# A change to a kernel

A Trainium2 kernel in raw Bass. Each change is traced through the code before it is run; then its result is given, and at the end why.

## The inputs

From the reference program:

~~~python
kernel_name = 'mk_decoder_preln_d1_seqx_r4_9ea7c8'
~~~

The reference program's inputs, by name, type and shape:

~~~text
x: float32 [4, 512, 512]
ctx_1024: float32 [4, 512, 256]
L0_attn_w_qkv: float32 [768, 512]
L0_attn_b_qkv: float32 [768]
L0_attn_w_out: float32 [512, 512]
L0_attn_b_out: float32 [512]
L0_xattn_in_proj_w: float32 [512, 256]
L0_xattn_conv_w: float32 [512, 4]
L0_xattn_conv_b: float32 [512]
L0_xattn_x_proj_w: float32 [48, 512]
L0_xattn_dt_proj_w: float32 [512, 16]
L0_xattn_dt_proj_b: float32 [512]
L0_xattn_A_log: float32 [512, 16]
L0_xattn_D: float32 [512]
L0_ffn_wq: float32 [512, 2048]
L0_ffn_bq: float32 [2048]
L0_ffn_wk: float32 [512, 2048]
L0_ffn_bk: float32 [2048]
L0_ffn_wv: float32 [512, 2048]
L0_ffn_bv: float32 [2048]
L0_ffn_wo: float32 [2048, 512]
L0_ffn_bo: float32 [512]
L0_ffn_ln1_w: float32 [512]
L0_ffn_ln1_b: float32 [512]
L0_ffn_ln2_w: float32 [512]
L0_ffn_ln2_b: float32 [512]
L0_ffn_w_gate: float32 [512, 4]
L0_ffn_we1: float32 [4, 512, 512]
L0_ffn_be1: float32 [4, 512]
L0_ffn_we2: float32 [4, 512, 512]
L0_ffn_be2: float32 [4, 512]
~~~

## The kernel

This version passes the check below. Parts that the changes do not touch are left out, as marked.

~~~python
from contextlib import ExitStack
import concourse.bass as bass
from concourse import mybir
F32 = mybir.dt.float32
BF16 = mybir.dt.bfloat16
ACT = mybir.ActivationFunctionType
ALU = mybir.AluOpType
AX = mybir.AxisListType
P = 128
B, S, D = 4, 512, 512
T = S // P
KC = D // P
# ... lines 13 to 15 left out
QC = H1 // HPC
# ... lines 17 to 22 left out
DM, DI, DS, DR, DC = 256, 512, 16, 16, 4
EC = DI // P
# ... lines 25 to 27 left out
H2, HD2 = 16, 128
G2 = 4
SCALE2 = 1.0 / float(HD2) ** 0.5
NEXP = 4
# ... lines 32 to 41 left out
def chunk_order():
# ... lines 43 to 51 left out
    for e in range(NEXP):
        if e + 1 < NEXP:
# ... lines 54 to 57 left out
CHUNK_AT = {(k, i): n for n, (k, i, _) in enumerate(CHUNKS)}
CHUNK_ROW = {"v": 0, "qk": 4, "wo": 12, "w1": 16, "w2": 20}
SPLIT_IN_STEP = {s: [n for n, c in enumerate(CHUNKS)
                     if n >= NPAIR and c[0] in ("v", "qk", "wo") and min(c[2], H2 + 1) - 2 == s]
                 for s in range(H2 + 2)}
_moe = [n for n, c in enumerate(CHUNKS) if c[0] in ("w1", "w2")]
# ... lines 64 to 70 stand in the diff
JCOLS = JC + JLAG
A_OUT1 = A_MAX + QC * A_CH
A_GATE = A_OUT1 + T
# ... lines 74 to 90 left out
        _n += 1
A_HT3 = _n
A_LOGITS = A_HT3 + KC
# ... lines 94 to 99 stand in the diff
for _s in range(H2 + 2 + NEXP):
    _k = 2 if _s >= H2 + 2 or len(ring_a_units(_s)) > T + 2 else 1
    _k = min(_k, NUNIT - _n - (2 * NEXP if _s < H2 + 2 else 0))
    SCAN_BESIDE.append(list(range(_n, _n + _k)))
    _n += _k
# ... lines 105 to 111 stand in the diff
 router_in router_exp comb hm_hi hm_lo x_added dve_own act_own""".split()
class Count:
    def __init__(self, sem):
        self.sem, self.n = sem, 0
    def one(self):
        self.n += 1
        return self.sem, 1
    def now(self):
        return self.sem, self.n
def build(nc, x, ctx_t, w_qkv, w_out, in_w, xp_w, dt_w, params, bias_rows, be2, chunks, ident, causal,
          rope, out):
    with ExitStack() as ctx:
        def sb(name, shape, dt=F32):
            return ctx.enter_context(nc.sbuf_tensor(name, shape, dt))
        s_ = {n: ctx.enter_context(nc.semaphore(n)) for n in SEMS}
# ... lines 127 to 146 left out
        xt = sb("xt", [P, T, D])
        hid = sb("hid", [P, T, D])
        ys = sb("ys", [P, EC, S])
        ht = sb("ht", [P, 2, KC, S], BF16)
        bst = sb("bst", [P, T, 6])
        bmv = sb("bmv", [P, T, 2])
        rs = sb("rs", [P, 2, T])
# ... lines 154 to 180 left out
        xn = pf
# ... lines 182 to 208 left out
        h1f, _ = carve(pt0, [KC, S])
        hm, at = carve(vp0, [2, 2, KC, S], BF16)
        gf, _ = carve(at, [KC, S])
        h2f = gf
# ... lines 213 to 231 left out
        def bank_a_at(n):
            return PS[:, n % 2] if n < A_HT2 else PS[:, (0, 1, 6)[(n - A_HT2) % 3]]
# ... lines 234 to 247 left out
        for src, dst in ((w_qkv, wqkv), (w_out, wout), (in_w, inw)):
# ... lines 249 to 254 left out
        with nc.Block() as block:
# ... lines 256 to 268 left out
            def _(dve):
                for i, (st, _, hi, lo) in enumerate(stages):
                    dve.wait_ge(s_["act_own"], i + 1)
                    nc.vector.tensor_tensor(lo, st, hi, ALU.subtract).then_inc(s_["dve_own"], 1)
                dve.wait_ge(s_["act_own"], len(stages) + 3)
                nc.vector.tensor_scalar(nega[:], nega[:], -1.0, None, ALU.mult).then_inc(s_["dve_own"], 1)
# ... lines 275 to 279 left out
        def run(b, main, ssm, split=False):
            ring = NPAIR if split else NRING
            scans = [] if ssm is None else SCAN_BESIDE if main else SCAN_ALONE
# ... lines 283 to 289 stand in the diff
            B_EXP = B_SC2 + 2 * H2
            with nc.Block() as block:
                def chunk_free(eng, n):
                    kind, i, _ = CHUNKS[n]
                    if kind == "v":
                        eng.wait_ge(s_["a_full"], A_AT["v", i, T - 1] + 1)
                    elif kind == "qk":
                        eng.wait_ge(s_["a_full"], A_AT["qk", 2 * i + 1, 1] + 1)
                    elif kind == "wo":
                        eng.wait_ge(s_["a_full"], A_AT["wo", i, T - 1] + 1)
# ... lines 300 to 306 stand in the diff
                    else:
                        eng.wait_ge(s_[f"pair_in{n % NRING}"], 16 * (n // NRING + 1))
                @block.sync
                def _(sp):
                    def store_pair(n):
                        sp.dma_start(pair_d[n], pair[:, n % NPAIR]).then_inc(s_[f"pair_out{n % NPAIR}"], 16)
                    def load_chunk(n):
                        if not split:
                            if n >= NRING:
                                chunk_free(sp, n - NRING)
                            sp.dma_start(pair[:, n % NRING], pair_d[n]).then_inc(s_[f"pair_in{n % NRING}"], 16)
                            return
                        if n >= NRAW:
                            sp.wait_ge(s_["ch_lo"], n - NRAW + 1)
# ... lines 321 to 367 left out
                    if ssm is not None:
                        sp.wait_ge(s_["b_free"], B_SSM + EC + 1)
                        sp.dma_start(xd_d, xd[DR:DR + 2 * DS]).then_inc(s_["xd_out"], 16)
                    if main:
                        for n in range(ring, len(CHUNKS)):
                            load_chunk(n)
                            if n - ring == CHUNK_AT["wo", 3]:
                                sp.wait_ge(s_["a_free"], A_HT3)
                                sp.dma_start(be2s[0:NEXP], be2).then_inc(s_["be2_in"], 16)
                            if n - ring == CHUNK_AT["w1", 0] and after is not None:
                                sp.wait_ge(s_["x_added"], T)
                                sp.dma_start(xt[:], x[after]).then_inc(s_["x_in"], 16)
                        if split:
                            sp.wait_ge(s_["ch_lo"], len(CHUNKS))
                            for n in range(len(CHUNKS) - NRAW, len(CHUNKS)):
                                store_pair(n)
# ... lines 384 to 390 stand in the diff
                def _(pe):
                    A, Bn = Count(s_["a_full"]), Count(s_["b_full"])
                    def bank_a():
                        if A.n >= 2:
                            pe.wait_ge(s_["a_free"], a_before(A.n))
                        return bank_a_at(A.n)
                    def bank_b():
                        if Bn.n >= 2:
                            pe.wait_ge(s_["b_free"], Bn.n - 1)
                        return bank_b_at(Bn.n)
# ... lines 401 to 408 stand in the diff
                            last.then_inc(*A.one())
                    def feat(k, t=None):
# ... lines 411 to 418 stand in the diff
                                last = pe3(dst, lambda q: wqkv[:, q, k, P * m:P * (m + 1)], feat(k),
                                           k == 0, k == KC - 1)
                            last.then_inc(*Bn.one())
                            if m == QC:
# ... lines 423 to 427 left out
                                last.then_inc(*A.one())
# ... lines 429 to 460 left out
                        for j in range(JCOLS + T * G1 + 1):
                            n = j - JCOLS
                            rows = list(range(JROWS * j, JROWS * (j + 1))) if j < JC * QC else []
# ... lines 464 to 480 left out
                    def in_project():
                        pe.wait_ge(s_["cx_lo"], 1)
                        for e in range(EC):
# ... lines 484 to 487 left out
                            last.then_inc(*Bn.one())
                    def x_project():
                        dst = bank_b()[:, 0]
                        pe.wait_ge(s_["u_done"], EC)
                        for e in range(EC):
                            last = nc.tensor.matmul(dst[0:DR + 2 * DS], xpw[:, e], us[:, e],
                                                    start=e == 0, stop=e == EC - 1)
                        last.then_inc(*Bn.one())
                    def dt_project(e):
                        dst = bank_b()[:, 0]
                        pe.wait_ge(s_["b_free"], B_SSM + EC + 1)
                        pe.wait_ge(s_["dtw_in"], 16)
                        nc.tensor.matmul(dst, dtw[0:DR, P * e:P * (e + 1)], xd[0:DR],
# ... lines 501 to 507 stand in the diff
                            pe.wait_ge(s_["ot_in"], 16 * 4 * R1)
                            for k in range(KC):
                                last = pe3(dst, lambda q: ot[:, q, k, P * t:P * (t + 1)],
# ... lines 511 to 517 stand in the diff
                            dst = bank_a()
                            pe.wait_ge(s_["gated"], EC)
                            for e in range(EC):
                                last = nc.tensor.transpose(dst[:, P * e:P * (e + 1)],
# ... lines 522 to 529 stand in the diff
                        g = s // G2
                        if s == 0:
                            pe.wait_ge(s_["ht_lo"], KC)
                        if s % G2 == 0:
                            n = CHUNK_AT["v", g]
                            chunk_there(pe, n)
                            for t in range(T):
                                dst = bank_a()
                                for k in range(KC):
                                    last = pe3(dst, feat(k, t), lambda q: pair[:, n % ring, q, D * k:D * (k + 1)],
                                               k == 0, k == KC - 1)
                                last.then_inc(*A.one())
# ... lines 542 to 622 left out
                    def expert_out(e):
# ... lines 624 to 626 left out
                        for t in range(T):
                            dst = bank_a()
                            for i in range(KC):
                                last = pe3(dst, lambda q: hm[:, e % 2, q, i, P * t:P * (t + 1)],
                                           lambda q: pair[:, n % ring, q, D * i:D * (i + 1)],
                                           i == 0, i == KC - 1)
                            last.then_inc(*A.one())
# ... lines 634 to 636 left out
                    for t in range(T):
                        last = nc.tensor.transpose(dst[0:NEXP, P * t:P * (t + 1)], gt[:, 7, t], identf[:])
                    last.then_inc(*A.one())
                    pe.wait_ge(s_["be2_in"], 16)
                    for t in range(T):
                        dst = bank_a()
                        pe.wait_ge(s_["a_free"], A_COMB + 1)
                        nc.tensor.matmul(dst, combt[0:NEXP, t], be2s[0:NEXP], start=True,
                                         stop=True).then_inc(*A.one())
# ... lines 646 to 653 stand in the diff
                    def inv_root(stats, w=1):
                        act.wait_ge(s_["ln_stats"], stats)
                        nc.scalar.activation(ra[:, 0:w], vv[:, 0:w], ACT.Ln).then_inc(*own.one())
                        act.wait_ge(*own.now())
                        nc.scalar.activation(rs[:, 0:w], ra[:, 0:w], ACT.Exp, scale=-0.5).then_inc(s_["ln_guess"], 1)
                    def pad_in(e):
# ... lines 660 to 664 left out
                        nc.scalar.activation(xpad[:, e % 2, DC - 1:DC - 1 + S], src[:, 0],
                                             ACT.Copy).then_inc(*Bf.one())
                    def silu(e):
                        act.wait_ge(s_["conv_done"], e + 1)
                        nc.scalar.activation(us[:, e], acc[:, e % 2], ACT.Silu).then_inc(s_["u_done"], 1)
                    def softplus(e):
# ... lines 671 to 675 left out
                        nc.scalar.activation(spt[:, k, 2], src[:, 0], ACT.Relu, bias=col("dt_b", e)).then_inc(*Bf.one())
                        act.wait_ge(*own.now())
# ... lines 678 to 683 stand in the diff
                            chunk_free(act, n - NPAIR)
                            act.wait_ge(s_[f"pair_out{n % NPAIR}"], 16 * (n // NPAIR))
                        nc.scalar.activation(pair[:, n % NPAIR, 0], raw[:, n % NRAW], ACT.Copy).then_inc(s_["ch_hi"], 1)
# ... lines 687 to 689 left out
                    if not main:
                        inv_root(STATS_AFTER)
                        act.wait_ge(s_["ctx_in"], 16)
                        nc.scalar.activation(cx[:, 0], cxf, ACT.Copy).then_inc(s_["cx_hi"], 1)
# ... lines 694 to 702 stand in the diff
                                act.wait_ge(s_["q_parts"], i - 1)
                                act.wait_ge(s_["stk_out"], 16 * (i - 1))
                            nc.scalar.activation(qf[:, i % 2], src[:, 0], ACT.Identity,
                                                 bias=col("bq1", i - 1) if i else col("bk1", 0)).then_inc(*Bf.one())
                            act.wait_ge(*Bf.now())
                            nc.scalar.activation(qpt[:, i % 2, 0], qf[:, i % 2], ACT.Copy).then_inc(s_["q_part"], 1)
                            act.wait_ge(s_["q_rest"], i + 1)
                            nc.scalar.activation(qpt[:, i % 2, 1], qres[:, i % 2], ACT.Copy).then_inc(s_["q_part"], 1)
                        for n in range(NPAIR if split else 0):
                            chunk_hi(n)
                        def out_hi(g):
                            act.wait_ge(s_["o_free_norm"], g + 1)
                            nc.scalar.activation(onp[:, g, 0], on[:, g % 2], ACT.Copy).then_inc(s_["on_hi"], 1)
                        for g in range(G1):
# ... lines 717 to 725 left out
                            if g == 0 and ssm is not None:
                                act.wait_ge(s_["ctx_in"], 16)
                                nc.scalar.activation(cx[:, 0], cxf, ACT.Copy).then_inc(s_["cx_hi"], 1)
                        if ssm is not None:
# ... lines 730 to 732 left out
                    if ssm is not None:
                        silu(0)
                        for e in range(2, EC):
# ... lines 736 to 749 stand in the diff
                    if ssm is not None:
                        softplus(2)
                    if main:
                        for k in range(KC):
                            act.wait_ge(s_["a_free"], A_HT2 + k + 1)
                            nc.scalar.activation(ht[:, 0, k], h1f[:, k], ACT.Copy).then_inc(s_["ht_hi"], 1)
                    if ssm is not None:
# ... lines 757 to 784 left out
                    for s in range(H2 + 2):
# ... lines 786 to 820 left out
                        if s >= 2:
# ... lines 822 to 828 left out
                            if h >= G2 and h % G2 == 0:
                                act.wait_ge(s_["a_full"], A_AT["wo", h // G2 - 1, T - 1] + 1)
                            nc.scalar.activation(op[:, 0, h % G2], of, ACT.Copy).then_inc(s_["o_hi"], 1)
# ... lines 832 to 837 stand in the diff
                        act.wait_ge(s_["a_free"], A_HT3 + k + 1)
                        nc.scalar.activation(ht[:, 0, k], h2f[:, k], ACT.Copy).then_inc(s_["ht_hi"], 1)
# ... lines 840 to 842 left out
                    act.wait_ge(s_["a_full"], A_LOGITS + 1)
                    act.wait_ge(s_["ht_lo"], 2 * KC)
                    for e in range(NEXP):
                        for i in range(KC):
                            src = full_b()
                            if e:
                                act.wait_ge(s_["hm_lo"], KC * (e - 1) + i + 1)
# ... lines 850 to 856 stand in the diff
                            inv_root(STATS_AFTER)
# ... lines 858 to 863 stand in the diff
                def _(pool):
                    def chunk_lo(n):
                        pool.wait_ge(s_["ch_hi"], n + 1)
                        nc.gpsimd.tensor_tensor(pair[:, n % NPAIR, 1], raw[:, n % NRAW], pair[:, n % NPAIR, 0],
                                                ALU.subtract).then_inc(s_["ch_lo"], 1)
                    def add_bias(dst, o, rows):
                        if rows:
                            pool.wait_ge(s_["ln_rows"], rows)
                        for t in range(T):
                            nc.gpsimd.tensor_tensor(dst[:, t], dst[:, t], brow[:, o:o + D],
                                                    ALU.add).then_inc(s_["bias_in"], 1)
                    def features_lo(f32, n):
                        for k in range(KC):
                            pool.wait_ge(s_["ht_hi"], KC * n + k + 1)
                            nc.gpsimd.tensor_tensor(ht[:, 1, k], f32[:, k], ht[:, 0, k],
                                                    ALU.subtract).then_inc(s_["ht_lo"], 1)
                    if main:
# ... lines 881 to 884 left out
                        add_bias(xt, 0, 0)
                        for n in range(NPAIR if split else 0):
                            chunk_lo(n)
                    if ssm is not None:
                        pool.wait_ge(s_["cx_hi"], 1)
                        nc.gpsimd.tensor_tensor(cx[:, 1], cxf, cx[:, 0], ALU.subtract).then_inc(s_["cx_lo"], 1)
                    if main:
                        for g in range(G1):
# ... lines 893 to 900 stand in the diff
                        if i >= NU:
                            pool.wait_ge(s_["y_acc"], i - NU + 1)
                        y = ys[:, NE * u:NE * (u + 1)]
                        nc.gpsimd.tensor_tensor(y, y, bx[:, i % 2], ALU.add).then_inc(s_["y_acc"], 1)
                    def inputs(step):
                        for i in scans[step]:
# ... lines 907 to 910 left out
                            if i == 0:
                                pool.wait_ge(s_["du_done"], EC)
                                pool.wait_ge(s_["y_init"], EC)
# ... lines 914 to 919 left out
                    for s in range(H2 + 2):
# ... lines 921 to 923 left out
                        if s < H2:
                            for w in range(2):
                                pool.wait_ge(s_["rope_hi"], 2 * s + w + 1)
                                nc.gpsimd.tensor_tensor(qr[:, s % 2, w, 1], rp[:, w], qr[:, s % 2, w, 0],
                                                        ALU.subtract).then_inc(s_["rope_lo"], 1)
                        if s >= 2:
                            h = s - 2
                            pool.wait_ge(s_["o_hi"], h + 1)
                            nc.gpsimd.tensor_tensor(op[:, 1, h % G2], of, op[:, 0, h % G2],
                                                    ALU.subtract).then_inc(s_["o_lo"], 1)
                        for n in SPLIT_IN_STEP[s] if split else []:
                            chunk_lo(n)
                    if not main:
                        return
# ... lines 938 to 944 stand in the diff
                            nc.gpsimd.tensor_tensor(hm[:, e % 2, 1, i], gf[:, i], hm[:, e % 2, 0, i],
                                                    ALU.subtract).then_inc(s_["hm_lo"], 1)
# ... lines 947 to 949 left out
                    if ssm is not None:
# ... lines 951 to 953 left out
                def _(dve):
                    Af, own = Count(s_["a_free"]), Count(s_["dve_own"])
                    stats, rows = Count(s_["ln_stats"]), Count(s_["ln_rows"])
                    norms = [0]
# ... lines 958 to 966 stand in the diff
                        dve.wait_ge(*own.now())
                        nc.vector.tensor_scalar(vv[:, 0], bmv[:, :, 1], EPS, None, ALU.add).then_inc(*stats.one())
# ... lines 969 to 977 stand in the diff
                        nc.vector.tensor_tensor(rn[:, 0:w], vv[:, 0:w], rn[:, 0:w], ALU.mult).then_inc(*own.one())
                        dve.wait_ge(*own.now())
                        nc.vector.tensor_scalar(rn[:, 0:w], rn[:, 0:w], -0.5, 1.5, ALU.mult,
                                                ALU.add).then_inc(*own.one())
# ... lines 982 to 1001 stand in the diff
                            nc.vector.tensor_tensor(
                                vaug[:, t, :, 0:HD1], src[:, P * t:P * (t + 1)].rearrange("p (g d) -> p g d", d=HD1),
                                brow[:, 2 * D:2 * D + P].rearrange("p (g d) -> p g d", d=HD1),
                                ALU.add).then_inc(*sem)
                        for i in range(QC + 1):
# ... lines 1007 to 1009 left out
                            nc.vector.tensor_tensor(qres[:, i % 2], qf[:, i % 2], qpt[:, i % 2, 0],
                                                    ALU.subtract).then_inc(s_["q_rest"], 1)
                            dve.wait_ge(s_["q_part"], 2 * i + 2)
                            nc.vector.tensor_tensor(qpt[:, i % 2, 2], qres[:, i % 2], qpt[:, i % 2, 1],
                                                    ALU.subtract).then_inc(s_["q_parts"], 1)
# ... lines 1015 to 1060 left out
                    def conv(e):
# ... lines 1062 to 1065 left out
                        nc.vector.tensor_scalar(a, xpad[:, e % 2, 0:S], col("conv_w", DC * e), col("conv_b", e),
                                                ALU.mult, ALU.add).then_inc(*own.one())
                        for j in range(1, DC):
                            dve.wait_ge(*own.now())
                            sem = (s_["conv_done"], 1) if j == DC - 1 else own.one()
                            nc.vector.scalar_tensor_tensor(a, xpad[:, e % 2, j:j + S], col("conv_w", DC * e + j),
                                                           a, ALU.mult, ALU.add).then_inc(*sem)
                    def delta(e):
                        dve.wait_ge(s_["sp_log"], e + 1)
                        k = e % 2
                        nc.vector.tensor_tensor(dl[:, e], spt[:, k, 2], spt[:, k, 0],
                                                ALU.add).then_inc(s_["delta_done"], 1)
                        dve.wait_ge(s_["delta_done"], e + 1)
                        nc.vector.tensor_tensor(du[:, e], dl[:, e], us[:, e], ALU.mult).then_inc(s_["du_done"], 1)
# ... lines 1080 to 1087 stand in the diff
                        for e in range(EC):
                            conv(e)
# ... lines 1090 to 1122 stand in the diff
                            nc.vector.tensor_scalar(ys[:, e], us[:, e], col("ssm_d", e), None,
                                                    ALU.mult).then_inc(s_["y_init"], 1)
                        delta(3)
                    def scan(i):
                        s, u = divmod(i, NU)
                        k = i % 2
                        dve.wait_ge(s_["bx_done"], i + 1)
                        dve.wait_ge(s_["da_done"], NE * (i + 1))
                        flat = bx[:, k].rearrange("p e n -> p (e n)")
                        nc.vector.tensor_tensor_scan(flat, da[:, k].rearrange("p e n -> p (e n)"), flat, 0.0,
                                                     ALU.mult, ALU.add).then_inc(*own.one())
                        dve.wait_ge(*own.now())
                        dve.wait_ge(s_[f"c_in{s % 2}"], 16 * (s // 2 + 1))
                        nc.vector.tensor_tensor(bx[:, k], bx[:, k], cb[:, s % 2].unsqueeze(1).to_broadcast([P, NE, S]),
                                                ALU.mult).then_inc(s_["prod_done"], 1)
                        if main:
                            return
                        dve.wait_ge(s_["prod_done"], i + 1)
                        y = ys[:, NE * u:NE * (u + 1)]
                        if i >= NU:
                            dve.wait_ge(s_["y_acc"], i - NU + 1)
                        nc.vector.tensor_tensor(y, y, bx[:, k], ALU.add).then_inc(s_["y_acc"], 1)
                    def diagonals(h):
                        dve.wait_ge(s_["b_free"], B_SC2 + 2 * (h + 1))
                        nc.vector.reciprocal(rc[:], sm[:, h % 2]).then_inc(*own.one())
                        dve.wait_ge(*own.now())
                        nc.vector.tensor_tensor(dg, identf[:].unsqueeze(1).to_broadcast([P, T, P]),
                                                rc[:].unsqueeze(2).to_broadcast([P, T, P]),
                                                ALU.mult).then_inc(s_["p_norm"], 1)
# ... lines 1152 to 1178 left out
                    def row_maxima(h):
                        for u in range(2):
# ... lines 1181 to 1186 left out
                            dve.wait_ge(*own.now())
                            nc.vector.tensor_scalar(nbs[:, 2 * u:2 * u + 2], nmx[:, 2 * u:2 * u + 2], SCALE2, None,
                                                    ALU.mult).then_inc(s_["nmax2"], 1)
                    def add_out(g, t):
                        if t == 0:
                            if g:
                                dve.wait_ge(s_["a_free"], A_AT["wo", g - 1, T - 1] + 1)
                            else:
                                dve.wait_ge(s_["bias_in"], 2 * T)
# ... lines 1196 to 1203 stand in the diff
                            for w in range(2):
                                rope_in(s, w)
                        units = list(scans[s]) if s < H2 + 2 else []
                        for t in range(T if main else 0):
# ... lines 1208 to 1210 left out
                                row_maxima(s - 1)
                            if s > G2 and s % G2 == 2:
# ... lines 1213 to 1225 stand in the diff
                        sem = sem or own.one()
                        ins.then_inc(*sem)
                        dve.wait_ge(sem[0], 1 if sem[0] is not own.sem else own.n)
                    def over_e(a):
                        return a.unsqueeze(2).to_broadcast([P, T, NEXP])
                    tt, tr = nc.vector.tensor_tensor, nc.vector.tensor_reduce
                    nc.vector.tensor_copy(gt[:, 4], src[:, 0:T * NEXP].rearrange("p (t e) -> p t e",
                                                                                e=NEXP)).then_inc(*Af.one())
                    dve.wait_ge(*Af.now())
                    step(tr(gv[:, 0], gt[:, 4], AX.X, ALU.max))
                    tt(gt[:, 0], gt[:, 4], over_e(gv[:, 0]), ALU.subtract).then_inc(s_["router_in"], 1)
                    dve.wait_ge(s_["router_exp"], 1)
                    step(tr(gv[:, 1], gt[:, 1], AX.X, ALU.add))
                    step(nc.vector.reciprocal(gv[:, 1], gv[:, 1]))
                    step(tt(gt[:, 4], gt[:, 1], over_e(gv[:, 1]), ALU.mult))
                    for e in range(NEXP):
# ... lines 1242 to 1247 left out
                        step(tr(gt[:, 6, :, e:e + 1], gt[:, 5], AX.X, ALU.add))
                    step(nc.vector.tensor_scalar(gt[:, 6], gt[:, 6], 1.5, None, ALU.is_lt))
                    step(tr(gv[:, 2], gt[:, 4], AX.X, ALU.max))
                    tt(gt[:, 2], gt[:, 4], over_e(gv[:, 2]), ALU.subtract).then_inc(s_["router_in"], 1)
                    dve.wait_ge(s_["router_exp"], 2)
                    step(tt(gt[:, 5], gt[:, 3], gt[:, 6], ALU.mult))
                    step(tr(gv[:, 3], gt[:, 5], AX.X, ALU.add))
                    step(nc.vector.reciprocal(gv[:, 3], gv[:, 3]))
                    step(tt(gt[:, 7], gt[:, 5], over_e(gv[:, 3]), ALU.mult), (s_["comb"], 1))
                    src = full_a()
                    nc.vector.tensor_copy(combt[0:NEXP].rearrange("p t n -> p (t n)"), src[0:NEXP]).then_inc(*Af.one())
                    dve.wait_ge(s_["x_added"], T)
                    for t in range(T):
                        src = full_a()
                        nc.vector.tensor_tensor(hid[:, t], src, hid[:, t], ALU.add).then_inc(*Af.one())
# ... lines 1263 to 1279 stand in the diff
        fresh()
        with nc.Fori(1, B - 1) as b:
            run(b, main=True, ssm=b + 1)
            fresh()
        run(B - 1, main=True, ssm=None)
# ... lines 1285 to 1346 left out
~~~

## The check

Each version is built for the chip and then run in the instruction-level simulator with its race detector on. The run must end, and the outputs must be finite and agree with the reference within bounds. A version can fail by a data race, a semaphore race, a deadlock, NaN or inf, wrong values, a read of memory that it has not written, or a refusal by the build. The simulator fills memory that was never written with NaN and refuses most reads of bytes that still belong to an earlier tile.

## Change 1, to the kernel above

~~~diff
--- before.py
+++ after.py
@@ -64,7 +64,7 @@
 SPLIT_IN_STEP[H2] = [_moe[0]]
 SPLIT_IN_STEP[H2 + 1] = _moe[1:3]
 SPLIT_IN_EXPERT = {0: [_moe[3]], 1: [_moe[4]], 2: _moe[5:7], 3: [_moe[7]]}
-A_HT1, A_V1, A_MAX = 0, KC, KC + 1
+A_V1, A_MAX = 0, 1
 A_CH = HPC * T + 1
 JC, JLAG = 2 * T, 2
 JROWS = HPC * T // JC
@@ -94,6 +94,7 @@
 A_COMB = A_LOGITS + 1
 A_BE2 = A_COMB + 1
 A_EXP = A_BE2 + T
+A_NEXT = A_EXP + T * (NEXP - 1)
 NUNIT = NU * DS
 SCAN_ALONE = [list(range(NU * _s, NU * (_s + 1))) for _s in range(DS)]
 SCAN_BESIDE, _n = [], 0
@@ -105,7 +106,7 @@
 assert _n == NUNIT
 SEMS = """const_in x_in be2_in raw_in0 raw_in1 stk_out stk_in0 stk_in1 stk_in2 kst_in m_in0 m_in1 ot_in ctx_in dtw_in xd_out b_in0 b_in1 c_in0 c_in1 y_out
  a_full a_free b_full b_free o_full o_free_norm o_free_head
- ln_stats ln_guess ln_rows ht_hi ht_lo bias_in ch_hi ch_lo pair_out0 pair_out1 pair_out2 pair_in0 pair_in1 pair_in2 pair_in3 pair_in4
+ ln_stats ln_guess ln_rows ht_hi ht_lo next_hi bias_in ch_hi ch_lo pair_out0 pair_out1 pair_out2 pair_in0 pair_in1 pair_in2 pair_in3 pair_in4
  q_part q_rest q_parts m_parts ones pv1 on_hi on_lo z_silu gated
  cx_hi cx_lo pad_zero conv_done u_done sp_log delta_done du_done y_init
  da_done bx_done prod_done y_acc v_hi rope_f rope_hi rope_lo nmax2 exp2 p_norm pt_hi o_hi o_lo
@@ -283,7 +284,11 @@
             scans = scans + [[]] * (H2 + 2 + NEXP - len(scans))
             after = ssm
             STATS_GATE, STATS_TWICE, STATS_MOE, STATS_AFTER = 1, 3, 4, 5 if main else 1
-            ROWS_GATE, ROWS_HID, ROWS_XN, ROWS_MOE = T, 2 * T, 3 * T, 4 * T
+            ROWS_GATE, ROWS_XN, ROWS_HID, ROWS_MOE, ROWS_AFTER = T, 2 * T, 3 * T, 4 * T, 5 * T if main else T
+            next_at = A_NEXT if main else 0
+            skip = KC if after is not None else 0
+            def a_expert(e):
+                return A_EXP + T * e + (skip if e == NEXP - 1 else 0)
             B_SC1 = (QC + 1) if main else 0
             B_SSM = B_SC1 + (2 * T * G1 if main else 0)
             B_SC2 = B_SSM + (2 * EC + 1 if ssm is not None else 0)
@@ -300,7 +305,7 @@
                     elif kind == "w1":
                         eng.wait_ge(s_["b_full"], B_EXP + KC * (i + 1))
                     else:
-                        eng.wait_ge(s_["a_full"], A_EXP + T * (i + 1))
+                        eng.wait_ge(s_["a_full"], a_expert(i) + T)
                 def chunk_there(eng, n):
                     if split:
                         eng.wait_ge(s_["ch_lo"], n + 1)
@@ -384,7 +389,7 @@
                             for k in range(NPAIR):
                                 sp.wait_ge(s_[f"pair_out{k}"], 16 * len(range(k, len(CHUNKS), NPAIR)))
                         for t in range(T):
-                            sp.wait_ge(s_["a_free"], A_EXP + T * (NEXP - 1) + t + 1)
+                            sp.wait_ge(s_["a_free"], a_expert(NEXP - 1) + t + 1)
                             sp.dma_start(out[b, :, t], hid[:, t]).then_inc(s_["y_out"], 16)
                         sp.wait_ge(s_["y_out"], 16 * T)
                 @block.tensor
@@ -401,8 +406,7 @@
                     def to_features(rows):
                         for k in range(KC):
                             dst = bank_a()
-                            if rows:
-                                pe.wait_ge(s_["ln_rows"], rows)
+                            pe.wait_ge(s_["ln_rows"], rows)
                             for t in range(T):
                                 last = nc.tensor.transpose(dst[:, P * t:P * (t + 1)],
                                                            xn[:, t, P * k:P * (k + 1)], identf[:])
@@ -411,8 +415,6 @@
                         c = slice(0, S) if t is None else slice(P * t, P * (t + 1))
                         return lambda part: ht[:, part, k, c]
                     if main:
-                        to_features(0)
-                        pe.wait_ge(s_["a_free"], A_HT1 + KC)
                         for m in [QC] + list(range(QC)):
                             dst = bank_b()[:, 0]
                             for k in range(KC):
@@ -501,7 +503,6 @@
                                          start=True, stop=True).then_inc(*Bn.one())
                     if ssm is not None:
                         in_project()
-                        x_project()
                     if main:
                         for t in range(T):
                             dst = bank_a()
@@ -511,7 +512,8 @@
                                            lambda q: wout[:, q, k], k == 0, k == KC - 1)
                             last.then_inc(*A.one())
                     if ssm is not None:
-                        for e in range(EC - 1):
+                        x_project()
+                        for e in range(2):
                             dt_project(e)
                     if main:
                         for t in range(T):
@@ -522,8 +524,10 @@
                                                            ys[:, e, P * t:P * (t + 1)], identf[:])
                             last.then_inc(*A.one())
                     if ssm is not None:
-                        dt_project(EC - 1)
+                        for e in range(2, EC):
+                            dt_project(e)
                     if not main:
+                        to_features(ROWS_AFTER)
                         return
                     to_features(ROWS_XN)
                     def project(s):
@@ -646,8 +650,10 @@
                     for e in range(NEXP):
                         if e + 1 < NEXP:
                             expert_in(e + 1)
+                        elif after is not None:
+                            to_features(ROWS_AFTER)
                         expert_out(e)
-                    assert A.n == A_EXP + T * NEXP and Bn.n == B_EXP + KC * NEXP
+                    assert A.n == a_expert(NEXP - 1) + T and Bn.n == B_EXP + KC * NEXP
                 @block.scalar
                 def _(act):
                     Bf, own = Count(s_["b_free"]), Count(s_["act_own"])
@@ -678,6 +684,11 @@
                         nc.scalar.activation(spt[:, k, 1], spt[:, k, 0], ACT.Exp, scale=-1.0).then_inc(*own.one())
                         act.wait_ge(*own.now())
                         nc.scalar.activation(spt[:, k, 0], spt[:, k, 1], ACT.Ln, bias=col("one", 0)).then_inc(s_["sp_log"], 1)
+                    def features_next():
+                        for k in range(KC):
+                            act.wait_ge(s_["a_full"], next_at + k + 1)
+                            nc.scalar.activation(ht[:, 0, k], bank_a_at(next_at + k),
+                                                 ACT.Copy).then_inc(s_["next_hi"], 1)
                     def chunk_hi(n):
                         act.wait_ge(s_[f"raw_in{n % 2}"], 16 * (n // 2 + 1))
                         if n >= NPAIR:
@@ -694,9 +705,6 @@
                         pad_in(0)
                         pad_in(1)
                     if main:
-                        for k in range(KC):
-                            act.wait_ge(s_["a_full"], A_HT1 + k + 1)
-                            nc.scalar.activation(ht[:, 0, k], bank_a_at(A_HT1 + k), ACT.Copy).then_inc(s_["ht_hi"], 1)
                         for i in range(QC + 1):
                             src = full_b()
                             if i >= 2:
@@ -736,14 +744,17 @@
                             pad_in(e)
                             silu(e - 1)
                         silu(EC - 1)
+                    if main:
+                        inv_root(STATS_GATE)
+                    if ssm is not None:
                         src = full_b()
                         nc.scalar.activation(xd[0:DR + 2 * DS], src[0:DR + 2 * DS, 0], ACT.Copy).then_inc(*Bf.one())
+                    if main:
+                        for t in range(T):
+                            act.wait_ge(s_["ln_rows"], ROWS_GATE - T + t + 1)
+                            nc.scalar.activation(xn[:, t], xn[:, t], ACT.Silu).then_inc(s_["z_silu"], 1)
+                    if ssm is not None:
                         softplus(0)
-                    if main:
-                        inv_root(STATS_GATE)
-                        act.wait_ge(s_["ln_rows"], ROWS_GATE)
-                        nc.scalar.activation(xn, xn, ACT.Silu).then_inc(s_["z_silu"], 1)
-                    if ssm is not None:
                         softplus(1)
                     if main:
                         inv_root(STATS_TWICE, 2)
@@ -832,6 +843,7 @@
                         for n in SPLIT_IN_STEP[s] if split else []:
                             chunk_hi(n)
                     if not main:
+                        features_next()
                         return
                     inv_root(STATS_MOE)
                     for k in range(KC):
@@ -850,7 +862,7 @@
                             nc.scalar.activation(gf[:, i], src[:, 0], ACT.Gelu,
                                                  bias=col("be1", KC * e + i)).then_inc(*Bf.one())
                             if e >= 2:
-                                act.wait_ge(s_["a_full"], A_EXP + T * (e - 1))
+                                act.wait_ge(s_["a_full"], a_expert(e - 2) + T)
                             act.wait_ge(*Bf.now())
                             nc.scalar.activation(hm[:, e % 2, 0, i], gf[:, i], ACT.Copy).then_inc(s_["hm_hi"], 1)
                         if e == 2 and after is not None:
@@ -858,6 +870,8 @@
                         decays(H2 + 2 + e)
                         if e + 1 < NEXP:
                             load_states(H2 + 3 + e)
+                        elif after is not None:
+                            features_next()
                         for n in SPLIT_IN_EXPERT[e] if split else []:
                             chunk_hi(n)
                 @block.gpsimd
@@ -893,8 +907,8 @@
                             pool.wait_ge(s_["on_hi"], g + 1)
                             nc.gpsimd.tensor_tensor(onp[:, g, 1], on[:, g % 2], onp[:, g, 0],
                                                     ALU.subtract).then_inc(s_["on_lo"], 1)
-                        features_lo(h1f, 1)
-                        add_bias(hid, D, ROWS_XN)
+                        features_lo(h1f, 0)
+                        add_bias(hid, D, ROWS_HID)
                     def add_product(i):
                         u = i % NU
                         pool.wait_ge(s_["prod_done"], i + 1)
@@ -938,7 +952,7 @@
                     pool.wait_ge(s_["ln_rows"], ROWS_MOE)
                     for t in range(T):
                         nc.gpsimd.tensor_tensor(hid[:, t], hid[:, t], xt[:, t], ALU.add).then_inc(s_["x_added"], 1)
-                    features_lo(h2f, 2)
+                    features_lo(h2f, 1)
                     for e in range(NEXP):
                         for i in range(KC):
                             pool.wait_ge(s_["hm_hi"], KC * e + i + 1)
@@ -958,9 +972,19 @@
                     def full_a():
                         dve.wait_ge(s_["a_full"], Af.n + 1)
                         return bank_a_at(Af.n)
-                    def norm_stats(src, twice=False):
-                        for t in range(T):
-                            nc.vector.bn_stats(bst[:, t], src[:, t]).then_inc(*own.one())
+                    def features_next():
+                        for k in range(KC):
+                            src = full_a()
+                            dve.wait_ge(s_["next_hi"], k + 1)
+                            nc.vector.tensor_tensor(ht[:, 1, k], src, ht[:, 0, k], ALU.subtract).then_inc(*Af.one())
+                    def norm_tile(src, t):
+                        nc.vector.bn_stats(bst[:, t], src[:, t]).then_inc(*own.one())
+                    def add_tile(dst, t):
+                        src = full_a()
+                        nc.vector.tensor_tensor(dst[:, t], src, dst[:, t], ALU.add).then_inc(*Af.one())
+                        dve.wait_ge(*Af.now())
+                        norm_tile(dst, t)
+                    def norm_stats(twice=False):
                         dve.wait_ge(*own.now())
                         for t in range(T):
                             nc.vector.bn_aggr(bmv[:, t], bst[:, t]).then_inc(*own.one())
@@ -969,9 +993,8 @@
                         if twice:
                             nc.vector.tensor_scalar(vv[:, 1], bmv[:, :, 1], 1.0 + EPS, EPS * EPS, ALU.mult,
                                                     ALU.add).then_inc(*stats.one())
-                    def norm_rows(src, dsts):
+                    def norm_root(w=1):
                         norms[0] += 1
-                        w = len(dsts)
                         dve.wait_ge(s_["ln_guess"], norms[0])
                         nc.vector.tensor_tensor(rn[:, 0:w], rs[:, 0:w], rs[:, 0:w], ALU.mult).then_inc(*own.one())
                         dve.wait_ge(*own.now())
@@ -982,20 +1005,16 @@
                         dve.wait_ge(*own.now())
                         nc.vector.tensor_tensor(rs[:, 0:w], rs[:, 0:w], rn[:, 0:w], ALU.mult).then_inc(*own.one())
                         dve.wait_ge(*own.now())
-                        for k, dst in enumerate(dsts):
-                            for t in range(T):
-                                nc.vector.tensor_scalar(dst[:, t], src[:, t], bmv[:, t, 0:1], rs[:, k, t:t + 1],
-                                                        ALU.subtract, ALU.mult).then_inc(*rows.one())
+                    def norm_rows(src, dst, k=0):
+                        for t in range(T):
+                            nc.vector.tensor_scalar(dst[:, t], src[:, t], bmv[:, t, 0:1], rs[:, k, t:t + 1],
+                                                    ALU.subtract, ALU.mult).then_inc(*rows.one())
                     def scaled_features(dst, name):
                         for k in range(KC):
                             src = full_a()
                             nc.vector.tensor_scalar(dst[:, k], src, col(name + "_w", k), col(name + "_b", k),
                                                     ALU.mult, ALU.add).then_inc(*Af.one())
                     if main:
-                        for k in range(KC):
-                            src = full_a()
-                            dve.wait_ge(s_["ht_hi"], k + 1)
-                            nc.vector.tensor_tensor(ht[:, 1, k], src, ht[:, 0, k], ALU.subtract).then_inc(*Af.one())
                         src = full_a()
                         for t in range(T):
                             sem = Af.one() if t == T - 1 else own.one()
@@ -1080,8 +1099,11 @@
                     if ssm is not None:
                         if not main:
                             dve.wait_ge(s_["x_in"], 16)
-                            norm_stats(xt)
-                            norm_rows(xt, [xn])
+                            for t in range(T):
+                                norm_tile(xt, t)
+                            norm_stats()
+                            norm_root()
+                            norm_rows(xt, xn)
                         else:
                             dve.wait_ge(s_["stk_out"], 16 * (QC + 1))
                         nc.vector.memset(xpad[:, :, 0:DC - 1], 0.0).then_inc(s_["pad_zero"], 1)
@@ -1090,33 +1112,28 @@
                     if main:
                         dve.wait_ge(s_["bias_in"], T)
                         for t in range(T):
-                            src = full_a()
-                            nc.vector.tensor_tensor(xt[:, t], src, xt[:, t], ALU.add).then_inc(*Af.one())
-                        dve.wait_ge(*Af.now())
-                        norm_stats(xt)
-                    if ssm is not None:
-                        delta(0)
-                    if main:
-                        norm_rows(xt, [xn])
+                            add_tile(xt, t)
+                        norm_stats()
+                        norm_root()
+                        norm_rows(xt, xn)
                         if ssm is not None:
                             nc.vector.memset(da[:, :, :, 0:1], 0.0).then_inc(*own.one())
-                        dve.wait_ge(s_["z_silu"], 1)
                         for e in range(EC):
+                            dve.wait_ge(s_["z_silu"], e + 1)
                             nc.vector.tensor_tensor(ys[:, e], ys[:, e], xn[:, e], ALU.mult).then_inc(s_["gated"], 1)
                         for t in range(T):
-                            src = full_a()
-                            nc.vector.tensor_tensor(xt[:, t], src, xt[:, t], ALU.add).then_inc(*Af.one())
-                        dve.wait_ge(*Af.now())
-                        norm_stats(xt, twice=True)
-                    if ssm is not None:
+                            add_tile(xt, t)
+                        norm_stats(twice=True)
+                    if ssm is not None:
+                        delta(0)
                         delta(1)
                     if main:
-                        norm_rows(xt, [hid, xn])
+                        norm_root(2)
+                        norm_rows(xt, xn, 1)
+                        scaled_features(h1f, "ln1")
+                        norm_rows(xt, hid)
                     if ssm is not None:
                         delta(2)
-                    if main:
-                        scaled_features(h1f, "ln1")
-                    if ssm is not None:
                         if not main:
                             nc.vector.memset(da[:, :, :, 0:1], 0.0).then_inc(*own.one())
                         for e in range(EC):
@@ -1196,8 +1213,6 @@
                         src = full_a()
                         nc.vector.tensor_tensor(hid[:, t], src, hid[:, t], ALU.add).then_inc(*Af.one())
                     for s in range(H2 + 3 if main else DS):
-                        if main and 2 <= s < H2 + 2:
-                            diagonals(s - 2)
                         if main and s < H2:
                             if s % G2 == 0:
                                 v_lo(s // G2)
@@ -1213,13 +1228,21 @@
                                 if units and t:
                                     scan(units.pop(0))
                                 add_out(s // G2 - 1, t)
+                                if s == H2 + 2:
+                                    dve.wait_ge(*Af.now())
+                                    norm_tile(hid, t)
+                        if len(units) and main:
+                            scan(units.pop(0))
+                        if main and 1 <= s <= H2:
+                            diagonals(s - 1)
                         for i in units:
                             scan(i)
                     if not main:
+                        features_next()
                         return
-                    dve.wait_ge(*Af.now())
-                    norm_stats(hid)
-                    norm_rows(hid, [xn])
+                    norm_stats()
+                    norm_root()
+                    norm_rows(hid, xn)
                     scaled_features(h2f, "ln2")
                     src = full_a()
                     def step(ins, sem=None):
@@ -1263,17 +1286,22 @@
                     for e in range(NEXP):
                         if e == 1 and after is not None:
                             dve.wait_ge(s_["x_in"], 16)
-                            norm_stats(xt)
+                            for t in range(T):
+                                norm_tile(xt, t)
+                            norm_stats()
                         for i in scans[H2 + 2 + e]:
                             scan(i)
                         dve.wait_ge(*Af.now())
+                        if e == NEXP - 1 and after is not None:
+                            features_next()
                         for t in range(T):
                             src = full_a()
                             nc.vector.scalar_tensor_tensor(hid[:, t], src, gt[:, 7, t, e:e + 1], hid[:, t],
                                                            ALU.mult, ALU.add).then_inc(*Af.one())
                         if e == 1 and after is not None:
-                            norm_rows(xt, [xn])
-                    assert Af.n == A_EXP + T * NEXP
+                            norm_root()
+                            norm_rows(xt, xn)
+                    assert Af.n == a_expert(NEXP - 1) + T
         run(0, main=False, ssm=0)
         fresh()
         run(0, main=True, ssm=1, split=True)
~~~

### Trace

1. Hunks in order.
   - Constants: `A_HT1` removed, `A_V1, A_MAX = 0, 1`, `A_NEXT` added; semaphore `next_hi` added.
   - Row totals reordered; `next_at`, `skip`, `a_expert`; `chunk_free` for w2 and the output store use `a_expert`.
   - PE: first `to_features(0)` and its `a_free` wait removed; `x_project` after the out matmuls; dt 0,1 before and 2,3 after the ys transposes; `to_features(ROWS_AFTER)` at the non-main end and in expert 3.
   - Act: `features_next` (ht[:,0]); HT1 copies removed; gate root ahead of the xd copy; Silu per tile.
   - Pool: `features_lo` indices 0 and 1, `add_bias(hid)` on `ROWS_HID`.
   - DVE: `features_next` (ht[:,1]), `norm_tile`, `add_tile`, `norm_root`, `norm_rows` with k; delta(0), h1f and hid order; `diagonals` moved; statistics at s = 18.

2. Do the A indices still name the same banks? The start shifts by KC = 4. Below `A_HT2` the bank is `n % 2`, so an even shift keeps parity; V1 moves from n = 4 to n = 0, bank 0 both times. From `A_HT2` on, the base is subtracted before `% 3`. `a_before` is left out; its text is unchanged, and the shift is uniform up to `A_NEXT`.

3. Who writes ht before the first q/k matmul in main? For batch 0, the non-main run: DVE `norm_rows(xt, xn)` brings `ln_rows` to T = 4, `ROWS_AFTER` = 4, PE transposes into n = 0..3, Act copies `bank_a_at(0 + k)` to ht[:,0,k] and increments `next_hi`, DVE waits `next_hi` k+1 and writes ht[:,1,k]. Both halves of every k are written. `run` encloses this in a Block and `fresh()` follows, the same passage by which xn formerly crossed. The removed PE wait guarded only writes now made in that earlier block.

4. Do PE, Act and DVE agree on the A order in main experts? PE: e = 2 ends with `expert_out(2)`, A.n = A_EXP+12 = `A_NEXT`. At e = 3 the `elif` issues four banks of transposes, A.n = A_EXP+16, then `expert_out(3)` to A_EXP+20. DVE at e = 3 drains the four in `features_next`, then four outputs. `a_expert(3)` = A_EXP+12+4, and plus T is A_EXP+20, so both asserts hold. Store t waits A_EXP+16+t+1. With `after` None, `skip` is 0 and the old counts return. Experts 0 to 2 have no skip.

5. Can ht be overwritten while experts read it? `expert_in(3)` is issued at e = 2, before the transposes. The Trainium skill's TensorE page says matmuls complete in program order, so `a_full` >= A_NEXT+1 implies that the ht reads finished. Pool's ht reads are covered by `act.wait_ge(s_["ht_lo"], 2 * KC)`. DVE's write follows Act's through `next_hi`. Act and DVE also read one PSUM bank in turn, ordered by the same wait; PE reuses it only after DVE's `a_free`.

6. Does that tail deadlock? Act reaches `features_next` after expert 3's GELUs and decays; those need `expert_in(3)` and `expert_out(1)`, both already issued. DVE finished e = 2 outputs, so PE has free banks. The k = 3 transpose needs an earlier transpose drained, which needs `next_hi` from Act and stands behind DVE's scans of e = 3. `ln_rows` reaches 20 at the end of DVE e = 1, on a guess that Act gives at its e = 2. It closes.

7. Row totals in main: gate 4, xn 8, hid 12, MoE 16, next 20. `ROWS_XN` = 8, `ROWS_HID` = 12: DVE does `norm_rows(xt, xn, 1)` first, hid with k = 0 after h1f. The old list was [hid, xn], so k = 0 for hid and k = 1 for xn are kept. Pool adds bias to hid at 12. `ln_guess` counts 1,2,3,4 match four `inv_root` calls; statistics 1,3,4,5 match.

8. The ht_hi and ht_lo counts: h1f was KC*1+k+1 in ht_hi and now starts at k+1, because the first four increments moved to `next_hi`. h2f has index 1. ht_lo never included the DVE halves, so PE's KC and Act's 2*KC stay right.

9. The middle section as a cycle question. PE: in_project, out matmuls, x_project, dt0, dt1, ys transposes, dt2, dt3, features. Act: silu(3), root(1), xd copy, four Silus, softplus 0, 1, root(3), softplus 2. DVE: convs, `add_tile` x4, stats, root, rows, gate, `add_tile` x4, stats, delta 0, 1, root(2).
   - Root 1 needs the out matmuls, which precede x_project.
   - dt0 waits `b_free` B_SSM+5, the xd copy, which does not wait for rows. dt1 has n = B_SSM+6 and waits B_SSM+5.
   - dt2 waits B_SSM+6, softplus(0), after the Silus, which need only DVE rows. dt3 waits B_SSM+7, softplus(1).
   - The ys transposes need `gated` 4, given Silus 1..4.
   - delta(0), delta(1) need softplus 0 and 1, whose dt matmuls precede the transposes; root(2) follows both on Act.
   - If softplus(2) waits for delta(0) to free spt slot 0 (line left out), DVE does it before `norm_root(2)`. No cycle.

10. Silu pieces: Act waits `ln_rows` t+1 for xn[:,t]; DVE waits `z_silu` e+1 and reads xn[:,e]. T = EC = 4 and D = S, so tiles match.

11. Statistics: `add_tile` waits `Af.now()` before `bn_stats`, `norm_stats` waits `own.now()` before `bn_aggr`. The VectorE page warns that a same-engine read after write needs a semaphore; these waits supply it. At s = 18, `add_out(3, t)` is the last hid addition, its `Af.now()` wait precedes each `norm_tile`, and all four t run.

12. Does `diagonals` overwrite dg under a PE reader? Formerly head s-1 ran at the start of step s+1, after step s's t loop and scans. Now it runs after the same t loop and at most one more scan. Scans wait on `bx_done`, `da_done`, `own`, `c_in`; none orders PE's dg reads, so the protection must come from the loop, which still precedes. Heads 0..15 at s = 1..16 are complete, `row_maxima(s - 1)` stands earlier.

13. Can it block a scan needed for head s-1's exponentials? A step holds at most two units, on different slots; slot reuse needs units of earlier steps, already scanned. The exact Act and Pool order is left out; printed lines show no cycle.

14. h1f now precedes delta(2), so h1f and spt slot 0 overlap in life; slot 1 already did through delta(3), after h1f before. The carve of spt is not printed, and nothing printed puts it in pt0.

15. Weighing: no count or order above breaks. The riskiest new access is the overwrite of ht by the next batch's features in expert 3, closed by `act.wait_ge(s_["a_full"], next_at + k + 1)` behind `expert_in(3)`. The moved `diagonals` leaves some doubt through left-out lines. The forecast is a pass.

Verdict before the run: it passes the check (chance of passing: 82 in 100).

### Result

The version passed the check.

## Why change 1 passed

A near version deadlocked:

~~~text
DeadlockException: Deadlock detected!
simulate(): machine quiescent with 23 timeline(s) still parked — deadlock:
  core 0 I-1040: parked on SemWait { wait: SyncWait { sync_type: semaphore, id: 136, ant_name: Some("ch_lo"), wait_mode: sem_ge_imm, wait_value: Some(4), wait_reg: None }, receive_overhead_ns: 0 }
  core 0 I-2021: parked on SemWait { wait: SyncWait { sync_type: semaphore, id: 132, ant_name: Some("ht_lo"), wait_mode: sem_ge_imm, wait_value: Some(4), wait_reg: None }, receive_overhead_ns: 12 }
[cut]
~~~

From that version to this one:

~~~diff
--- before.py
+++ after.py
@@ -908,5 +908,5 @@
                             nc.gpsimd.tensor_tensor(onp[:, g, 1], on[:, g % 2], onp[:, g, 0],
                                                     ALU.subtract).then_inc(s_["on_lo"], 1)
-                        features_lo(h1f, 1)
+                        features_lo(h1f, 0)
                         add_bias(hid, D, ROWS_HID)
                     def add_product(i):
@@ -953,5 +953,5 @@
                     for t in range(T):
                         nc.gpsimd.tensor_tensor(hid[:, t], hid[:, t], xt[:, t], ALU.add).then_inc(s_["x_added"], 1)
-                    features_lo(h2f, 2)
+                    features_lo(h2f, 1)
                     for e in range(NEXP):
                         for i in range(KC):
~~~

The version holds because Pool's waits were renumbered with the counter they read. The change removes Act's first KC = 4 increments of `ht_hi` and puts the next batch's copies on `next_hi`. In one main run `ht_hi` now goes 1..4 for h1f and 5..8 for h2f. `pool.wait_ge(s_["ht_hi"], KC * n + k + 1)` must therefore take n = 0 and n = 1, as `features_lo(h1f, 0)` and `features_lo(h2f, 1)` do.

The near version keeps `features_lo(h1f, 1)`, which waits for 5..8. Before h2f only 4 increments exist, and the h2f copies come after all the attention steps. These need `ht_lo`, so a cycle forms. The message fits: I-2021 is parked on `ht_lo` >= 4, the value of `pe.wait_ge(s_["ht_lo"], KC)` at s = 0. I-1040 is parked on `ch_lo` >= 4, likely the SP or another reader of converted chunks, because Pool sits in `features_lo` and never reaches the `chunk_lo(n)` calls of the steps. The message does not name the engines.

The old n = 1 and n = 2 were right in the passing kernel because the HT1 copies supplied increments 1..4. The deciding rule, that a wait on a semaphore whose increments are all 1, as on `ht_hi`, needs as many increments as its value, comes from the code and the message.

On a chip. No chip run of this version is shown, and a pass in the simulator leaves that open.

The trace in hindsight. Step 8 decided it: it recounts `ht_hi` from k+1 for h1f, gives h2f index 1, and keeps `ht_lo` at KC and 2*KC. That is the place where the near version stops. Steps 12 and 13 rest on left-out lines: the PE reads of `dg` and the exact Act and Pool order. Step 12's "the protection must come from the loop" is an inference. Step 14 rests on an unprinted carve, and step 9 on an unprinted wait for the spt slot. The pass settles these doubts for the simulator's schedule and its race detector, though it does not show which left-out line gives the order.

To carry over. When a change moves some increments of a counting semaphore to another semaphore, recount every remaining wait on the old one from zero, on every engine, including indices passed through a helper such as `features_lo(f32, n)`.
